# A change to a kernel

A Trainium2 kernel in Tile for eight cores. Each change is traced through the code before it is run; then its result is given, and at the end why.

## The inputs

From the reference program:

~~~python
kernel_name = 'mk_conv_seq_d2_conv_nchw64_1021e3'
~~~

The reference program's inputs, by name, type and shape, before any split over the cores:

~~~text
x: bfloat16 [16, 64, 64, 64]
L0_conv_conv_w1: bfloat16 [64, 64, 3, 3]
L0_conv_conv_b1: bfloat16 [64]
L0_conv_conv_w2: bfloat16 [64, 64, 3, 3]
L0_conv_conv_b2: bfloat16 [64]
L0_conv_in_proj_w: bfloat16 [64, 256]
L0_conv_conv1d_w: bfloat16 [128, 1, 4]
L0_conv_conv1d_b: bfloat16 [128]
L0_conv_x_proj_w: bfloat16 [128, 36]
L0_conv_dt_proj_w: bfloat16 [4, 128]
L0_conv_dt_proj_b: bfloat16 [128]
L0_conv_A_log: bfloat16 [128, 16]
L0_conv_D: bfloat16 [128]
L0_conv_out_proj_w: bfloat16 [128, 64]
L1_conv_w_cam: bfloat16 [64, 64]
L1_conv_w_q: bfloat16 [32, 64]
L1_conv_w_k: bfloat16 [32, 64]
L1_conv_w_v: bfloat16 [64, 64]
L1_conv_w_bn: bfloat16 [64, 128]
~~~

## The kernel

This version passes the check below.

~~~python
import concourse.bass as bass
import concourse.tile as tile
from concourse import mybir
from concourse.masks import make_identity
F32 = mybir.dt.float32
I32 = mybir.dt.int32
BF = mybir.dt.bfloat16
AF = mybir.ActivationFunctionType
ALU = mybir.AluOpType
AX = mybir.AxisListType
T = 1024
CHUNKS = (((0, 1024), (1024, 1024), (2048, 1024), (3072, 1024)),
          ((0, 1024), (1024, 1024), (2048, 1024), (3072, 512), (3584, 512)))
NS = 16
PIECES = (((0, 8),), ((0, 4), (4, 7), (7, 8)))
def input_shard_spec():
    return {"x": (("core_a", "core_b", "hbm"), None, None, None)}
def kernel(tc, ins, outs):
    nc = tc.nc
    out = outs[0]
    with tc.sbuf_pool(name="sb", bufs=1) as sb, tc.psum_pool(name="ps", bufs=1) as ps:
        K(tc, nc, ins, out, sb, ps).run()
class Im:
    pass
class InOrder:
    def __init__(self, tc, eng):
        self.tc, self.eng = tc, eng
    def __getattr__(self, name):
        f = getattr(self.eng, name)
        def g(*a, **k):
            return self.tc.keep_in_program_order(f(*a, **k))
        return g
class Engines:
    def __init__(self, tc, nc):
        self.dram_tensor = nc.dram_tensor
        for e in ("tensor", "vector", "scalar", "gpsimd", "sync"):
            setattr(self, e, InOrder(tc, getattr(nc, e)))
class K:
    def __init__(self, tc, nc, ins, out, sb, ps):
        self.tc, self.nc, self.ins, self.out, self.sb, self.ps = tc, Engines(tc, nc), ins, out, sb, ps
        self.raw = nc
        self.pw = {k[8:]: v for k, v in ins.items() if k.startswith("L0_conv_")}
        self.aw = {k[8:]: v for k, v in ins.items() if k.startswith("L1_conv_")}
        self.n = 0
    def t(self, shape, dt, tag, bufs=1):
        self.n += 1
        return self.sb.tile(shape, dt, name=f"{tag}_{self.n}", tag=tag, bufs=bufs)
    def big(self):
        self.n += 1
        return self.ps.tile([128, 1024], F32, name=f"big_{self.n}", tag="big", bufs=2)
    def yb(self):
        self.n += 1
        return self.ps.tile([128, 1024], F32, name=f"y_{self.n}", tag="y", bufs=1)
    def mm(self, shape=(128, 512), dt=F32):
        self.n += 1
        return self.ps.tile(list(shape), dt, name=f"m_{self.n}", tag="m", bufs=1)
    def av(self):
        self.n += 1
        return self.ps.tile([128, 512], F32, name=f"av_{self.n}", tag="av", bufs=1)
    def job(self, pe, evac, eng="v", first=True):
        self.mq[0 if first else 1].append((pe, evac, eng))
    def job_evac(self, eng="va"):
        if self.mp is not None and self.mp[2] in eng:
            ev, x, _ = self.mp
            self.mp = None
            ev(x)
            return True
        return False
    def job_start(self):
        if self.mp is None:
            for q in self.mq:
                if q:
                    pe, ev, e = q.pop(0)
                    self.mp = (ev, pe(), e)
                    return
    def later(self, d, f):
        assert d > 0
        self.misc.setdefault(self.hs + d, []).append(f)
    def run_misc(self):
        for f in self.misc.pop(self.hs, []):
            f()
        self.job_evac()
    def run(self):
        self.misc, self.hs = {}, 0
        self.hold, self.inflight = False, 0
        self.tail, self.sends, self.copies = False, [], []
        self.mq, self.mp = ([], []), None
        self.groups, self.units, self.cur_av, self.acc_ev = [], [], None, None
        self.t_dve = self.t_act = 0.0
        self.weights()
        self.conv_alloc()
        self.conv_weights(1)
        self.conv1(0, 16, True)
        self.conv1(16, 17, True)
        self.conv_weights(2)
        self.scan_weights()
        self.conv2(0, 16, True)
        im = [self.setup_image(0), self.setup_image(1)]
        self.pre([(im[0], 0)], [])
        steps = [(i, c, k) for i in range(2) for c in range(len(CHUNKS[i])) for k in range(NS // 2)]
        N = len(steps)
        def at(st, f):
            self.misc.setdefault(2 * st, []).append(f)
        at(-3, lambda: self.conv1(17, 33))
        at(-2, self.attn_weights)
        at(-1, lambda: self.conv2(16, 32))
        at(1, lambda: self.conv1(33, 49))
        at(3, lambda: self.pre([(im[0], 1)], [(im[0], 0), (im[0], 1)]))
        at(4, lambda: self.conv2(32, 48))
        at(5, lambda: self.conv1(49, 64))
        at(6, lambda: self.conv2(48, 64))
        at(8, lambda: self.pre([(im[0], 2), (im[1], 2)], [(im[0], 2), (im[1], 2)]))
        at(15, lambda: self.pre([(im[0], 3), (im[1], 3)], [(im[0], 3), (im[1], 3)]))
        at(19, lambda: self.pre([(im[1], 0), (im[1], 1)], [(im[1], 0), (im[1], 1)]))
        self.S = {}
        for s in range(-3, N + 2):
            if s + 3 < N:
                i, c, k = steps[s + 3]
                self.loads(s + 3, im[i], c, k)
            if 0 <= s + 2 < N:
                self.da(s + 2)
            for d in (1, 2):
                if 0 <= s + d < N and (s + d) % 4 == 3 == 2 * d - 1 or 0 <= s + d < N and d == 1 and (s + d) % 4 != 3:
                    self.dbu(s + d)
            for m in range(2):
                self.hs = 2 * s + m
                if 0 <= s < N:
                    self.scan1(s, m)
                self.run_misc()
                if 0 <= s < N:
                    f = self.S[s].n / T
                    self.fill((3.0 if s < 46 else 3.8) * f, 1.04 * f)
                self.job_start()
                while self.sends:
                    self.sends.pop(0)()
            if 0 <= s < N:
                self.hc(s)
            if 2 <= s <= N + 1:
                self.sums(s - 2)
                i, c, k = steps[s - 2]
                if k == NS // 2 - 1:
                    self.later(2, lambda i=i, c=c: self.post(im[i], c))
        for f in self.copies:
            f()
        self.tail = True
        while self.misc or self.work() or self.mp or any(self.mq):
            self.hs += 1
            self.run_misc()
            if self.work():
                self.unit()
            self.job_start()
            while self.sends:
                self.sends.pop(0)()
    def fill(self, dve, act):
        self.t_dve += dve
        self.t_act += act
        while self.work() and self.t_act + 0.9 <= self.t_dve:
            self.unit()
            self.t_act += 0.9
            if not self.job_evac("a"):
                self.job_start()
        if not self.work():
            self.t_act = max(self.t_act, self.t_dve)
    def weights(self):
        nc, t, pw, aw = self.nc, self.t, self.pw, self.aw
        self.xin = t([128, 64, 64], BF, "vT", 2)
        xf = self.ins["x"].rearrange("b c h w -> (b c) h w")
        self.wb, self.cw, self.cb, self.cbs = [], [], [], []
        for k in (1, 2):
            wb = t([128, 128, 9], BF, "h", 4)
            nc.vector.memset(wb[0:64, 64:128, :], 0.0)
            nc.vector.memset(wb[64:128, 0:64, :], 0.0)
            b0 = t([128, 1], BF, f"cb{k}b")
            self.wb.append((wb, b0))
        def conv_dma(k):
            wb, b0 = self.wb[k - 1]
            for im in range(2):
                (nc.scalar, nc.sync)[im].dma_start(
                    out=wb[64 * im:64 * im + 64, 64 * im:64 * im + 64, :].rearrange("p a b -> p (a b)"),
                    in_=pw[f"conv_w{k}"].rearrange("o i a b -> o (i a b)"))
            for im in range(2):
                nc.scalar.dma_start(out=b0[64 * im:64 * im + 64, :], in_=pw[f"conv_b{k}"][:].unsqueeze(1))
        conv_dma(1)
        nc.sync.dma_start(out=self.xin[:, 0:18, :], in_=xf[:, 0:18, :])
        conv_dma(2)
        D = self.D = {}
        def load(name, shape):
            if name not in D:
                D[name] = t(shape, BF, *{"c1": ("fw", 2), "wj": ("res", 2)}.get(name, (name,)))
            return nc.sync.dma_start
        for im in range(2):
            load("win", [128, 256])(out=D["win"][64 * im:64 * im + 64, :], in_=pw["in_proj_w"][:, :])
        load("xp", [128, 36])(out=D["xp"][:], in_=pw["x_proj_w"][:, :])
        load("dtw", [4, 128])(out=D["dtw"][:], in_=pw["dt_proj_w"][:, :])
        load("c1", [128, 128, 4])(out=D["c1"][:].rearrange("p d j -> p (d j)"),
             in_=pw["conv1d_w"].rearrange("d a j -> (d a j)").unsqueeze(0).broadcast_to([128, 512]))
        for name in ("conv1d_b", "dt_proj_b", "D"):
            load(name, [128, 1])(out=D[name][:], in_=pw[name][:].unsqueeze(1))
        alv = pw["A_log"].rearrange("(g d) n -> n d g", d=8)
        for n in range(NS):
            load("al", [128, NS])(out=D["al"][8 * n:8 * n + 8, :], in_=alv[n])
        for r0, r1 in ((18, 34), (34, 64)):
            nc.sync.dma_start(out=self.xin[:, r0:r1, :], in_=xf[:, r0:r1, :])
        load("wq", [32, 64])(out=D["wq"][:], in_=aw["w_q"][:, :])
        load("wk", [32, 64])(out=D["wk"][:], in_=aw["w_k"][:, :])
        load("wcam", [64, 64])(out=D["wcam"][:], in_=aw["w_cam"][:, :])
        load("wbn", [64, 128])(out=D["wbn"][:], in_=aw["w_bn"][:, :])
        load("wv", [128, 64])(out=D["wv"][64:128, :], in_=aw["w_v"][:, :])
        for im in range(2):
            load("wo", [128, 2, 64])(out=D["wo"][:, im, :], in_=pw["out_proj_w"][:, :])
        self.wo = D["wo"]
        idf = t([128, 128], F32, "idf")
        make_identity(self.raw, idf[:])
        idb = t([128, 128], BF, "idb")
        nc.vector.tensor_copy(idb[:], idf[:])
        self.idf, self.idb = idf, idb
    def conv_weights(self, k):
        nc, t = self.nc, self.t
        wb, b0 = self.wb[k - 1]
        wt = t([128, 9, 128], BF, f"cwt{k}")
        for n0, n1, tag in ((0, 5, "m"), (5, 9, "av")):
            p = self.ps.tile([128, 5, 128], BF, name=f"cwp{k}{n0}", tag=tag, bufs=1)
            for j in range(n0, n1):
                self.nc.tensor.transpose(p[:, j - n0, :], wb[:, :, j], self.idb[:])
            nc.vector.tensor_copy(wt[:, n0:n1, :], p[:, 0:n1 - n0, :])
        self.cw.append(wt)
        b1 = t([128, 1], F32, f"cb{k}f")
        nc.vector.tensor_copy(b1[:], b0[:])
        b2 = t([128, 1], F32, f"cb{k}s")
        nc.vector.tensor_scalar(b2[:], b1[:], 0.01, None, ALU.mult)
        self.cbs.append(b2)
        self.cb.append(b1)
    def scan_weights(self):
        nc, t, D = self.nc, self.t, self.D
        idf, idb = self.idf, self.idb
        self.win, self.xp = D["win"], D["xp"]
        p = self.mm((4, 128), BF)
        nc.tensor.transpose(p[:], self.xp[:, 0:4], idb[:])
        xpT = t([4, 128], BF, "xpT")
        nc.vector.tensor_copy(xpT[:], p[:])
        p = self.mm((128, 128))
        nc.tensor.matmul(p[:], xpT[:], D["dtw"][:], start=True, stop=True)
        self.wdt = t([128, 128], BF, "wdt")
        nc.vector.tensor_copy(self.wdt[:], p[:])
        wj = t([128, 4, 128], BF, "res", 2)
        for j in range(4):
            nc.vector.tensor_tensor(wj[:, j, :], self.win[:, 0:128], D["c1"][:, :, j], ALU.mult)
        self.wj = wj
        def vec(key):
            b1 = t([128, 1], F32, key + "f")
            nc.vector.tensor_copy(b1[:], D[key][:])
            return b1
        self.c1b = vec("conv1d_b")
        self.dtb = vec("dt_proj_b")
        Dv = vec("D")
        self.diagD = t([128, 128], BF, "diagD")
        nc.vector.tensor_scalar(self.diagD[:], idf[:], Dv[:], None, ALU.mult)
        i8 = t([128, 8], F32, "i8")
        nc.vector.tensor_reduce(i8[:], idf[:].rearrange("p (n d) -> p d n", d=8), axis=AX.X, op=ALU.add)
        self.sel = t([128, 4, 32], BF, "sel")
        nc.vector.memset(self.sel[:], 0.0)
        for r in range(4):
            nc.vector.tensor_copy(self.sel[:, r, 8 * r:8 * r + 8], i8[:])
        alf = t([128, NS], F32, "alf")
        nc.vector.tensor_scalar(alf[:], D["al"][:], 85.0, None, ALU.min)
        ae = t([128, NS], F32, "ae")
        nc.scalar.activation(ae[:], alf[:], AF.Exp)
        self.A = t([128, NS], F32, "A")
        nc.vector.tensor_scalar(self.A[:], ae[:], -1.0, None, ALU.mult)
    def attn_weights(self):
        nc, t, D = self.nc, self.t, self.D
        idf, idb = self.idf, self.idb
        p = self.mm((64, 64))
        nc.tensor.matmul(p[:], D["wq"][:], D["wk"][:], start=True, stop=True)
        self.gT = t([64, 2, 64], BF, "gT")
        nc.vector.tensor_copy(self.gT[:, 0, :], p[:])
        nc.vector.tensor_copy(self.gT[:, 1, :], p[:])
        ga = t([64, 64], F32, "gabs")
        g1 = t([64, 1], F32, "g1")
        nc.scalar.activation(ga[:], p[:], AF.Abs, accum_out=g1[:])
        p = self.mm((64, 64))
        nc.tensor.transpose(p[:], ga[:], idf[0:64, 0:64])
        g2 = t([64, 1], F32, "g2")
        nc.vector.tensor_reduce(g2[:], p[:], axis=AX.X, op=ALU.add)
        g3 = t([64, 1], F32, "g3")
        nc.vector.tensor_scalar(g3[:], g1[:], g2[:], 0.5, ALU.add, ALU.mult)
        self.gb = t([64, 128], F32, "gb")
        nc.vector.tensor_copy(self.gb[:], g3[:].to_broadcast([64, 128]))
        self.wvc = t([64, 128], BF, "wvc")
        p = self.mm((64, 64), BF)
        nc.tensor.transpose(p[:], D["wcam"][:], idb[0:64, 0:64])
        nc.vector.tensor_copy(self.wvc[:, 64:128], p[:])
        p = self.mm((128, 64), BF)
        nc.tensor.transpose(p[:], D["wbn"][:], idb[0:64, 0:64])
        self.wbnT = t([128, 64], BF, "wbnT")
        nc.vector.tensor_copy(self.wbnT[:], p[:])
        p = self.mm((64, 64))
        nc.tensor.matmul(p[:], D["wv"][64:128, :], self.wbnT[64:128, :], start=True, stop=True)
        nc.vector.tensor_copy(self.wvc[:, 0:64], p[:])
    def conv_alloc(self):
        self.y1 = self.t([128, 64, 64], BF, "vT", 2)
        self.y2 = self.t([128, 64, 64], BF, "xk", 2)
    def conv1(self, r0, r1, first=False):
        self.conv(self.xin, self.y1, 0, r0, r1, first)
    def conv2(self, r0, r1, first=False):
        self.conv(self.y1, self.y2, 1, r0, r1, first)
    def conv(self, src, dst, k, row0, row1, first):
        nc, t = self.nc, self.t
        taps = [(1, 1)] + [(a, b) for a in range(3) for b in range(3) if (a, b) != (1, 1)]
        p = self.big()
        for r0 in range(row0, row1, 8):
            r1 = min(r0 + 8, row1)
            off = 64 * (r0 - row0)
            po = p[:, off:off + 64 * (r1 - r0)].rearrange("p (r w) -> p r w", w=64)
            for q, (dy, dx) in enumerate(taps):
                lo = max(r0, 1 - dy)
                hi = min(r1, 65 - dy)
                wl, wh = max(0, 1 - dx), min(64, 65 - dx)
                self.nc.tensor.matmul(
                    po[:, lo - r0:hi - r0, wl:wh], self.cw[k][:, dy * 3 + dx, :],
                    src[:, lo + dy - 1:hi + dy - 1, wl + dx - 1:wh + dx - 1],
                    start=(q == 0), stop=(q == 8))
        if first:
            self.conv_evac(dst, k, row0, row1, p, first)
        else:
            self.later(1, lambda: self.conv_evac(dst, k, row0, row1, p, first))
    def conv_evac(self, dst, k, row0, row1, p, first):
        nc = self.nc
        x = p[:, 0:64 * (row1 - row0)]
        y = dst[:, row0:row1, :].rearrange("p r w -> p (r w)")
        if first:
            lo = self.t([128, T], F32, "qp", 2)
            nc.scalar.activation(lo[:, 0:64 * (row1 - row0)], x, AF.Identity, bias=self.cbs[k][:], scale=0.01)
            nc.vector.scalar_tensor_tensor(y, x, self.cb[k][:], lo[:, 0:64 * (row1 - row0)], ALU.add, ALU.max)
        else:
            nc.scalar.activation(y, x, AF.Identity, bias=self.cb[k][:])
            z = self.t([128, T], BF, "x1", 1)[:, 0:64 * (row1 - row0)]
            nc.vector.tensor_scalar(z, y, 0.01, None, ALU.mult)
            nc.vector.tensor_tensor(y, y, z, ALU.max)
            self.t_act += 1.0
    def setup_image(self, i):
        t = self.t
        im = Im()
        im.i = i
        im.u, im.zs, im.dr, im.acc = {}, {}, {}, {}
        im.xk = None
        im.carry = t([128, NS], BF, "carry", 2)
        im.xm = im.res = im.mc = None
        im.done, im.stored, im.mine = [], [], {}
        return im
    def pre(self, us_of, zs_of):
        nc, t = self.nc, self.t
        H = (slice(0, 512), slice(512, 1024))
        us = {}
        self.flush()
        def store(im, name, c, src, rows, eng=nc.scalar):
            d = nc.dram_tensor(f"{name}_{im.i}_{c}", [rows, T], BF)
            eng.dma_start(out=d[:, :], in_=src[:])
            im.dr.setdefault(c, {})[name] = d
        def project(group, w, taps):
            ps = [self.big() for _ in group]
            for q in range(2):
                for n, j in enumerate(taps):
                    for (im, c), p in zip(group, ps):
                        pt = slice(64 * im.i, 64 * im.i + 64)
                        y = self.y2[pt].rearrange("p r w -> p (r w)")
                        s0 = c * T + 512 * q
                        sh = 3 - j
                        lo = max(s0, sh)
                        nc.tensor.matmul(p[:, 512 * q + lo - s0:512 * q + 512], w(pt, j), y[:, lo - sh:s0 + 512 - sh],
                                         start=(n == 0), stop=(n == len(taps) - 1))
            return ps
        for g in range(0, len(us_of), 2):
            for (im, c), p in zip(us_of[g:g + 2], project(us_of[g:g + 2], lambda pt, j: self.wj[pt, j, :], (3, 2, 1, 0))):
                us[im.i, c] = t([128, T], BF, "u", 2)
                nc.scalar.activation(us[im.i, c][:], p[:], AF.Silu, bias=self.c1b[:])
        for g in range(0, len(zs_of), 2):
            for (im, c), p in zip(zs_of[g:g + 2], project(zs_of[g:g + 2], lambda pt, j: self.win[pt, 128:256], (3,))):
                z = t([128, T], BF, "zs", 2)
                nc.scalar.activation(z[:], p[:], AF.Silu)
                store(im, "zs", c, z, 128)
        for im, c in us_of:
            u = us[im.i, c]
            de = t([128, T], BF, "de", 2)
            p = self.big()
            for q in range(2):
                nc.tensor.matmul(p[:, H[q]], self.wdt[:], u[:, H[q]], start=True, stop=True)
            nc.scalar.activation(de[:], p[:], AF.Softplus, bias=self.dtb[:])
            store(im, "de", c, de, 128)
            bcs = t([32, T], BF, "bcs", 2)
            p = self.big()
            for q in range(2):
                nc.tensor.matmul(p[0:32, H[q]], self.xp[:, 4:36], u[:, H[q]], start=True, stop=True)
            nc.scalar.activation(bcs[:], p[0:32, :], AF.Copy)
            store(im, "bc", c, bcs, 32)
            du = t([128, T], BF, "du", 2)
            first = c == 0 and im.i == 0
            eng = nc.vector if first else nc.gpsimd
            eng.tensor_tensor(du[:], de[:], u[:], ALU.mult)
            store(im, "du", c, du, 128, nc.sync if first else nc.gpsimd)
            store(im, "u", c, u, 128)
        self.t_act += 2.9 * len(us_of) + len(zs_of) + 3.9
    def loads(self, s, im, c, k):
        nc, t = self.nc, self.t
        o = Im()
        self.S[s] = o
        t0, n = CHUNKS[im.i][c]
        o.im, o.c, o.k, o.n = im, c, k, n
        dr = im.dr[t0 // T]
        ts = slice(t0 % T, t0 % T + n)
        de, du, bc = dr["de"], dr["du"], dr["bc"]
        if k == 0:
            im.br = t([128, T], BF, "br", 2)
            im.cr = t([128, T], BF, "cr", 2)
            nc.sync.dma_start(out=im.br[:, 0:n], in_=bc[0:16, ts].unsqueeze(1).broadcast_to([16, 8, n]))
            nc.sync.dma_start(out=im.cr[:, 0:n], in_=bc[16:32, ts].unsqueeze(1).broadcast_to([16, 8, n]))
        if k == 2:
            im.u[c] = t([128, T], BF, "ul", 2)
            nc.sync.dma_start(out=im.u[c][:, 0:n], in_=dr["u"][:, ts])
        if k == 7:
            im.zs[c] = t([128, T], BF, "zl", 2)
            nc.sync.dma_start(out=im.zs[c][:, 0:n], in_=dr["zs"][:, ts])
        o.br, o.cr = im.br, im.cr
        dev = de[:, ts].rearrange("(j r d) t -> r d j t", r=4, d=8)
        duv = du[:, ts].rearrange("(j r d) t -> r d j t", r=4, d=8)
        r, jj = k // 2, k % 2
        o.dl = t([128, 2, T], BF, "dl", 3)
        o.db = t([128, 2, T], BF, "db", 4)
        for tile_, view in ((o.dl, dev), (o.db, duv)):
            for m in range(2):
                nc.sync.dma_start(out=tile_[:, m, 0:n],
                                  in_=view[r][:, 2 * jj + m, :].unsqueeze(0).broadcast_to([16, 8, n]))
    def dbu(self, s):
        o = self.S[s]
        n = o.n
        eng = self.nc.gpsimd if s % 4 == 3 else self.nc.vector
        eng.tensor_tensor(o.db[:, :, 0:n], o.db[:, :, 0:n], o.br[:, 0:n].unsqueeze(1).to_broadcast([128, 2, n]),
                          ALU.mult)
    def da(self, s):
        o = self.S[s]
        o.da = []
        for m in range(2):
            g = 4 * (2 * (o.k % 2) + m) + o.k // 2
            d = self.t([128, T], F32, "da", 6)
            self.nc.scalar.activation(d[:, 0:o.n], o.dl[:, m, 0:o.n], AF.Exp, scale=self.A[:, g:g + 1])
            o.da.append(d)
    def scan1(self, s, m):
        nc = self.nc
        o = self.S[s]
        if m == 0:
            o.h = self.t([128, 2, T], BF, "h", 4)
        g = 2 * o.k + m
        init = 0.0 if o.c == 0 else o.im.carry[:, g:g + 1]
        nc.vector.tensor_tensor_scan(o.h[:, m, 0:o.n], o.da[m][:, 0:o.n], o.db[:, m, 0:o.n], init, ALU.mult, ALU.add)
    def hc(self, s):
        nc = self.nc
        o = self.S[s]
        n = o.n
        if o.c < len(CHUNKS[o.im.i]) - 1:
            nc.gpsimd.tensor_copy(o.im.carry[:, 2 * o.k:2 * o.k + 2].unsqueeze(2), o.h[:, :, n - 1:n])
        nc.gpsimd.tensor_tensor(o.h[:, :, 0:n], o.h[:, :, 0:n], o.cr[:, 0:n].unsqueeze(1).to_broadcast([128, 2, n]),
                                ALU.mult)
    def sums(self, s):
        nc = self.nc
        o = self.S.pop(s)
        im, c = o.im, o.c
        r, jj = o.k // 2, o.k % 2
        if o.k == 0:
            im.py = self.yb()
            for q in range(o.n // 512):
                nc.tensor.matmul(im.py[:, 512 * q:512 * q + 512], self.diagD[:], im.u[c][:, 512 * q:512 * q + 512],
                                 start=True, stop=False)
        for q in range(o.n // 512):
            for m in range(2):
                j = 2 * jj + m
                nc.tensor.matmul(im.py[32 * j:32 * j + 32, 512 * q:512 * q + 512], self.sel[:, r, :],
                                 o.h[:, m, 512 * q:512 * q + 512], start=False, stop=(r == 3),
                                 tile_position=(0, 32 * j))
    def post(self, im, c):
        nc, t = self.nc, self.t
        t0, n = CHUNKS[im.i][c]
        nq = n // 512
        sl = slice(t0, t0 + n)
        H = (slice(0, 512), slice(512, 1024))
        eng = "a" if im.i == 0 else "v"
        yg = t([128, T], BF, "yg", 1)
        nc.vector.tensor_tensor(yg[:, 0:n], im.py[:, 0:n], im.zs[c][:, 0:n], ALU.mult)
        x1 = t([128, T], BF, "x1", 1)
        if im.xk is None:
            im.xk = t([128, 4096], BF, "xk", 2)
            im.qp = t([128, 4096], BF, "qp", 2)
            im.vT = t([128, 32, 192], BF, "vT", 2)
            nc.gpsimd.memset(im.vT[:, :, 64:128], 1.0)
        def out_proj(q):
            def pe():
                p = self.mm()
                self.nc.tensor.matmul(p[:], self.wo[:].rearrange("p a b -> p (a b)"), yg[:, H[q]], start=True, stop=True)
                return p
            def evac(p):
                self.evac(im, x1[:, H[q]], p[:])
                if q == nq - 1:
                    self.later(2 if im.i == 0 else 1, bound)
            self.job(pe, evac, eng)
        def bound():
            xm = t([64, 1], F32, "xm", 4)
            nc.vector.tensor_reduce(xm[:], x1[0:64, 0:n], axis=AX.X, op=ALU.max, apply_absolute_value=True)
            if im.xm is not None:
                xn = t([64, 1], F32, "xm", 4)
                nc.vector.tensor_tensor(xn[:], xm[:], im.xm[:], ALU.max)
                xm = xn
            im.xm = xm
            if c == 0:
                im.x1d = nc.dram_tensor(f"x1_{im.i}", [64, 4096], BF)
            nc.sync.dma_start(out=im.x1d[:, sl], in_=x1[0:64, 0:n])
            x2 = t([64, 1], F32, "x2", 2)
            nc.vector.tensor_tensor(x2[:], xm[:], xm[:], ALU.mult)
            def pe():
                p = self.mm((128, 1))
                self.nc.tensor.matmul(p[:], self.gb[:], x2[:], start=True, stop=True)
                return p
            def evac(p):
                s = t([128, 1], F32, "s", 2)
                nc.vector.tensor_scalar(s[:], p[:], 30.0, None, ALU.is_le)
                im.s = s
                nc.vector.tensor_scalar(im.xk[:, sl], x1[:, 0:n], s[:], None, ALU.mult)
                for q in range(nq):
                    qproj(q)
                for h in range(nq):
                    values(h)
                if t0 + n == 4096:
                    self.fallback(im)
            self.later(1, lambda: self.job(pe, evac))
        def qproj(q):
            def pe():
                p = self.mm()
                self.nc.tensor.matmul(p[:], self.gT[:].rearrange("p a b -> p (a b)"), x1[0:64, H[q]], start=True, stop=True)
                return p
            def evac(p):
                dst = im.qp[:, t0 + 512 * q:t0 + 512 * q + 512]
                if im.i == 0:
                    self.nc.scalar.activation(dst, p[:], AF.Copy, scale=im.s[:])
                    self.t_act += 0.5
                else:
                    nc.vector.tensor_scalar(dst, p[:], im.s[:], None, ALU.mult)
            self.job(pe, evac, eng)
        def values(h):
            m0 = t0 // 128 + 4 * h
            def pe():
                p = self.mm()
                for q in range(4):
                    m = m0 + q
                    self.nc.tensor.matmul(p[:, 128 * q:128 * q + 128], im.xk[0:64, 128 * m:128 * m + 128], self.wvc[:],
                             start=True, stop=True)
                return p
            def evac(p):
                dst = im.vT[:, m0:m0 + 4, :].rearrange("p a (b e) -> p a b e", b=3)[:, :, 0:3:2, :]
                self.evac(im, dst, p[:].rearrange("p (a b e) -> p a b e", a=4, b=2))
                if h == nq - 1:
                    self.extend(im, c)
            self.job(pe, evac, eng)
        for q in range(nq):
            out_proj(q)
    def evac(self, im, dst, src):
        if im.i == 0:
            self.nc.scalar.activation(dst, src, AF.Copy)
            self.t_act += 0.5
        else:
            self.nc.vector.tensor_copy(dst, src)
    def extend(self, im, c):
        t0, n = CHUNKS[im.i][c]
        k1 = (t0 + n) // 128
        pending = {g[1]: g for g in self.groups if g[0] is im}
        for qb in range(k1 // 4):
            if qb in pending:
                pending[qb][3] = k1
            else:
                self.groups.append([im, qb, 0 if qb >= t0 // 512 else t0 // 128, k1])
        if k1 == 32:
            self.groups.sort(key=lambda g: (g[0].i, g[1]) if g[0] is im else (g[0].i, 0))
    def work(self):
        return self.units or self.groups
    def peek(self, j):
        while len(self.units) <= j and self.groups:
            im, qb, m0, m1 = self.groups.pop(0)
            self.units += [[im, qb, m, m == m0, m == m1 - 2, None] for m in range(m0, m1, 2)]
        return self.units[j] if j < len(self.units) else None
    def energy(self, u):
        if u is None or u[5] is not None:
            return
        im, qb, m = u[0:3]
        u[5] = p = self.big()
        self.inflight += 1
        for g in range(2):
            self.nc.tensor.matmul(p[:, 512 * g:512 * g + 512],
                                  im.xk[64 * g:64 * g + 64, 128 * (m + g):128 * (m + g) + 128],
                                  im.qp[64 * g:64 * g + 64, 512 * qb:512 * qb + 512], start=True, stop=True)
    def unit(self):
        nc, t = self.nc, self.t
        u = self.peek(0)
        im, qb, m, first, end, _ = u
        self.energy(u)
        if not self.hold:
            self.energy(self.peek(1))
        pt = t([128, 1024], BF, "P", 3)
        nc.scalar.activation(pt[:], u[5][:], AF.Exp)
        self.inflight -= 1
        if not self.hold:
            self.energy(self.peek(2))
        if self.acc_ev is not None:
            self.acc_ev()
            self.acc_ev = None
        if first:
            self.cur_av = self.av()
        po = self.cur_av
        for g in range(2):
            nc.tensor.matmul(po[:], im.vT[:, m + g, 0:128], pt[:, 512 * g:512 * g + 512],
                             start=(first and g == 0), stop=(end and g == 1))
        self.units.pop(0)
        if end:
            def ev():
                a = t([128, 512], F32, "acc", 9)
                nc.scalar.activation(a[:], po[:], AF.Copy)
                self.t_act += 0.48
                def add():
                    if qb in im.acc:
                        (nc.vector if self.tail else nc.gpsimd).tensor_tensor(a[:], a[:], im.acc[qb][:], ALU.add)
                    im.acc[qb] = a
                    if m == 30:
                        im.done.append(qb)
                        if im.mc is not None:
                            self.finals(im)
                self.later(1, add)
            if not self.work():
                ev()
            else:
                self.acc_ev = ev
    def channel(self, im):
        nc, t = self.nc, self.t
        e0 = t([64, 64], F32, "ce0", 2)
        e = t([64, 64], F32, "ce", 2)
        sm = t([64, 1], F32, "csm", 2)
        nm = t([64, 1], F32, "cnm", 2)
        def energy():
            p = self.mm((64, 64))
            for m in range(32):
                self.nc.tensor.matmul(p[:], im.vT[:, m, 128:192], im.vT[:, m, 128:192], start=(m == 0), stop=(m == 31))
            return p
        def rowmax(p):
            mx = t([64, 1], F32, "cmx", 2)
            nc.vector.tensor_copy(e0[:], p[:])
            nc.vector.tensor_reduce(mx[:], e0[:], axis=AX.X, op=ALU.max)
            nc.vector.tensor_scalar(nm[:], mx[:], -1.0, None, ALU.mult)
            self.later(2, lambda: self.nc.scalar.activation(e[:], e0[:], AF.Exp, bias=nm[:], accum_out=sm[:]))
            self.later(3, normalise)
        def normalise():
            r = t([64, 1], F32, "crc", 2)
            nc.vector.reciprocal(r[:], sm[:])
            at = t([64, 64], BF, "cat", 2)
            nc.vector.tensor_scalar(at[:], e[:], r[:], None, ALU.mult)
            def pe():
                p = self.mm((64, 64))
                self.nc.tensor.matmul(p[:], at[:], self.wbnT[0:64, :], start=True, stop=True)
                return p
            def evac(p):
                im.mc = t([64, 64], BF, "mc", 2)
                nc.vector.tensor_copy(im.mc[:], p[:])
                self.finals(im)
            self.later(1, lambda: self.job(pe, evac))
        self.job(energy, rowmax)
    def finals(self, im):
        done, im.done = im.done, []
        for n, qb in enumerate(done):
            self.later(n + 1, lambda qb=qb: self.final(im, qb))
    def final(self, im, qb):
        nc, t = self.nc, self.t
        a = im.acc[qb]
        r = t([64, 512], F32, "fr", 1)
        nc.vector.reciprocal(r[:], a[64:128, :])
        w = t([64, 512], BF, "fw", 2)
        (nc.vector if self.tail else nc.gpsimd).tensor_tensor(w[:], a[0:64, :], r[:], ALU.mult)
        def pe1():
            pf = self.mm((64, 512))
            qs = slice(512 * qb, 512 * qb + 512)
            nc.tensor.matmul(pf[:], im.mc[:], im.xk[0:64, qs], start=True, stop=False)
            nc.tensor.matmul(pf[:], self.idb[0:64, 0:64], im.xk[0:64, qs], start=False, stop=False)
            nc.tensor.matmul(pf[:], self.idb[0:64, 0:64], w[:], start=False, stop=True)
            return pf
        def evac1(pf):
            im.res = t([64, 512], BF, "res", 2)
            r0, c0 = 64 * (qb // 2 % 2), 512 * (qb % 2)
            nc.vector.scalar_tensor_tensor(im.res[:], pf[:], im.s[0:64, :], im.slow[qb // 4][r0:r0 + 64, c0:c0 + 512],
                                           ALU.mult, ALU.add)
            for b0, b1 in PIECES[im.i]:
                if b0 <= qb < b1:
                    if (b0, b1) not in im.mine:
                        im.mine[b0, b1] = nc.dram_tensor(f"mine_{im.i}_{b0}", [64, 512 * (b1 - b0)], BF)
                    nc.sync.dma_start(out=im.mine[b0, b1][:, 512 * (qb - b0):512 * (qb - b0) + 512], in_=im.res[:])
                    im.stored.append(qb)
                    if all(q in im.stored for q in range(b0, b1)):
                        self.sends.append(lambda: self.send(im, b0, b1))
                    break
        self.later(1, lambda: self.job(pe1, evac1, first=False))
    def send(self, im, b0, b1):
        nc = self.raw
        from concourse.kernels.custom_comms.mesh import tile_mesh_allgather_device
        mine = im.mine[b0, b1]
        w = 512 * (b1 - b0)
        ev = nc.dram_tensor(f"every_{im.i}_{b0}", [8, 64, w], BF)
        tile_mesh_allgather_device(self.tc, ev[:, :, :], mine[:, :], replica_groups=[list(range(8))])
        o = self.out.rearrange("(r i) c h w -> r i c (h w)", i=2)[:, im.i, :, 512 * b0:512 * b1]
        if self.tail:
            nc.gpsimd.dma_start(out=o, in_=ev[:, :, :])
        else:
            self.copies.append(lambda: self.nc.gpsimd.dma_start(out=o, in_=ev[:, :, :]))
    def flush(self):
        self.hold = True
        while self.inflight:
            self.unit()
            self.t_act += 0.9
        self.hold = False
    def fallback(self, im):
        tc, nc, t = self.tc, self.raw, self.t
        im.slow = [t([128, 1024], BF, "du", 2) for _ in range(2)]
        for x in im.slow:
            self.nc.gpsimd.memset(x[:], 0.0)
        si = t([1, 1], I32, "si", 2)
        self.nc.vector.tensor_copy(si[:], im.s[0:1, :])
        def load():
            im.safe = nc.values_load(si[:], min_val=0, max_val=1)
        def branch():
            self.flush()
            if self.mp is not None:
                self.job_evac()
            with tc.If(im.safe < 1):
                self.true_max(im)
            self.later(1, lambda: self.channel(im))
        self.later(2, load)
        self.later(4, branch)
    def true_max(self, im):
        tc, nc, t = self.tc, self.raw, self.t
        X = [t([64, 1024], BF, ("u", "zs")[b // 2], 2) for b in range(4)]
        for b in range(4):
            nc.sync.dma_start(out=X[b][:], in_=im.x1d[:, 1024 * b:1024 * b + 1024])
        vS = [t([128, 16, 64], BF, "de", 2) for _ in range(2)]
        cS = [t([128, 16, 64], BF, "bcs", 2) for _ in range(2)]
        for m in range(32):
            if m % 4 == 0:
                p = self.mm()
            nc.tensor.matmul(p[:, 128 * (m % 4):128 * (m % 4) + 128], X[m // 8][:, 128 * (m % 8):128 * (m % 8) + 128],
                             self.wvc[:], start=True, stop=True)
            if m % 4 == 3:
                pv = p[:].rearrange("p (a e) -> p a e", a=4)
                ms = slice(m % 16 - 3, m % 16 + 1)
                nc.vector.tensor_copy(vS[m // 16][:, ms, :], pv[:, :, 0:64])
                nc.vector.tensor_copy(cS[m // 16][:, ms, :], pv[:, :, 64:128])
        p = self.mm((64, 64))
        for m in range(32):
            nc.tensor.matmul(p[:], cS[m // 16][:, m % 16, :], cS[m // 16][:, m % 16, :], start=(m == 0), stop=(m == 31))
        mx = t([64, 1], F32, "cmx", 2)
        nc.vector.tensor_reduce(mx[:], p[:], axis=AX.X, op=ALU.max)
        nm = t([64, 1], F32, "cnm", 2)
        nc.vector.tensor_scalar(nm[:], mx[:], -1.0, None, ALU.mult)
        e = t([64, 64], F32, "ce", 2)
        sm = t([64, 1], F32, "csm", 2)
        nc.scalar.activation(e[:], p[:], AF.Exp, bias=nm[:], accum_out=sm[:])
        r = t([64, 1], F32, "crc", 2)
        nc.vector.reciprocal(r[:], sm[:])
        at = t([64, 64], BF, "cat", 2)
        nc.vector.tensor_scalar(at[:], e[:], r[:], None, ALU.mult)
        p = self.mm((64, 64))
        nc.tensor.matmul(p[:], at[:], self.wbnT[0:64, :], start=True, stop=True)
        mc = t([64, 64], BF, "smc")
        nc.vector.tensor_copy(mc[:], p[:])
        qs = t([64, 128], BF, "sq")
        mx4 = t([128, 4], F32, "smx")
        nmx = t([128, 1], F32, "snm")
        sums = t([128, 4], F32, "ssum")
        rs = t([128, 1], F32, "srs")
        acc = t([128, 64], F32, "sacc")
        w = t([128, 64], BF, "sw")
        P = t([128, 1024], BF, "P", 3)
        PT = t([128, 8, 128], BF, "P", 3)
        for b in range(4):
            with tc.For_i(0, 1024, 128) as i:
                xq = X[b][:, bass.ds(i, 128)]
                p = self.mm((64, 128))
                nc.tensor.matmul(p[:], self.gT[:, 0, :], xq, start=True, stop=True)
                nc.vector.tensor_copy(qs[:], p[:])
                def energy(mb):
                    p = self.big()
                    for h in range(2):
                        nc.tensor.matmul(p[:, 512 * h:512 * h + 512], qs[:], X[mb][:, 512 * h:512 * h + 512],
                                         start=True, stop=True)
                    return p
                for mb in range(4):
                    p = energy(mb)
                    nc.vector.tensor_reduce(mx4[:, mb:mb + 1], p[:], axis=AX.X, op=ALU.max)
                nc.vector.tensor_reduce(nmx[:], mx4[:], axis=AX.X, op=ALU.max)
                nc.vector.tensor_scalar(nmx[:], nmx[:], -1.0, None, ALU.mult)
                for mb in range(4):
                    p = energy(mb)
                    nc.scalar.activation(P[:], p[:], AF.Exp, bias=nmx[:], accum_out=sums[:, mb:mb + 1])
                    p = self.mm((128, 8, 128), BF)
                    for j in range(8):
                        nc.tensor.transpose(p[:, j, :], P[:, 128 * j:128 * j + 128], self.idb[:])
                    nc.vector.tensor_copy(PT[:], p[:])
                    p = self.mm((128, 64))
                    for j in range(8):
                        nc.tensor.matmul(p[:], PT[:, j, :], vS[mb // 2][:, 8 * (mb % 2) + j, :], start=(j == 0),
                                         stop=(j == 7))
                    if mb == 0:
                        nc.vector.tensor_copy(acc[:], p[:])
                    else:
                        nc.vector.tensor_tensor(acc[:], p[:], acc[:], ALU.add)
                nc.vector.tensor_reduce(rs[:], sums[:], axis=AX.X, op=ALU.add)
                nc.vector.reciprocal(rs[:], rs[:])
                nc.vector.tensor_scalar(w[:], acc[:], rs[:], None, ALU.mult)
                p = self.mm((64, 128))
                nc.tensor.matmul(p[:], w[:], self.idb[:], start=True, stop=False)
                nc.tensor.matmul(p[:], mc[:], xq, start=False, stop=False)
                nc.tensor.matmul(p[:], self.idb[0:64, 0:64], xq, start=False, stop=True)
                r0 = 64 * (b % 2)
                nc.vector.tensor_copy(im.slow[b // 2][r0:r0 + 64, bass.ds(i, 128)], p[:])
~~~

## The check

Each version is built for the chip and then run in the instruction-level simulator with its race detector on. The run must end, and the outputs must be finite and agree with the reference within bounds. A version can fail by a data race, a semaphore race, a deadlock, NaN or inf, wrong values, a read of memory that it has not written, or a refusal by the build. The simulator fills memory that was never written with NaN and refuses most reads of bytes that still belong to an earlier tile. Tile gives a tile its slot at its first write; tiles of one tag take their slots in the order in which the code first writes them, while other ready work may be reordered; a deadlock over slots is found when the kernel is built.

## Change 1, to the kernel above

~~~diff
--- before.py
+++ after.py
@@ -82,7 +82,7 @@
         self.job_evac()
     def run(self):
         self.misc, self.hs = {}, 0
-        self.hold, self.inflight = False, 0
+        self.hold, self.inflight, self.block = False, 0, False
         self.tail, self.sends, self.copies = False, [], []
         self.mq, self.mp = ([], []), None
         self.groups, self.units, self.cur_av, self.acc_ev = [], [], None, None
@@ -96,22 +96,22 @@
         self.scan_weights()
         self.conv2(0, 16, True)
         im = [self.setup_image(0), self.setup_image(1)]
-        self.pre([(im[0], 0)], [])
+        self.pre([(im[0], 0)], [], True)
         steps = [(i, c, k) for i in range(2) for c in range(len(CHUNKS[i])) for k in range(NS // 2)]
         N = len(steps)
         def at(st, f):
             self.misc.setdefault(2 * st, []).append(f)
         at(-3, lambda: self.conv1(17, 33))
-        at(-2, self.attn_weights)
-        at(-1, lambda: self.conv2(16, 32))
+        at(0, lambda: self.conv2(16, 32))
         at(1, lambda: self.conv1(33, 49))
+        at(2, self.attn_weights)
         at(3, lambda: self.pre([(im[0], 1)], [(im[0], 0), (im[0], 1)]))
         at(4, lambda: self.conv2(32, 48))
         at(5, lambda: self.conv1(49, 64))
-        at(6, lambda: self.conv2(48, 64))
-        at(8, lambda: self.pre([(im[0], 2), (im[1], 2)], [(im[0], 2), (im[1], 2)]))
+        at(7, lambda: self.pre([(im[0], 2), (im[1], 2)], [(im[0], 2), (im[1], 2)]))
+        at(9, lambda: self.conv2(48, 64))
         at(15, lambda: self.pre([(im[0], 3), (im[1], 3)], [(im[0], 3), (im[1], 3)]))
-        at(19, lambda: self.pre([(im[1], 0), (im[1], 1)], [(im[1], 0), (im[1], 1)]))
+        at(23, lambda: self.pre([(im[1], 0), (im[1], 1)], [(im[1], 0), (im[1], 1)]))
         self.S = {}
         for s in range(-3, N + 2):
             if s + 3 < N:
@@ -154,7 +154,7 @@
     def fill(self, dve, act):
         self.t_dve += dve
         self.t_act += act
-        while self.work() and self.t_act + 0.9 <= self.t_dve:
+        while self.work() and not self.block and self.t_act + 0.9 <= self.t_dve:
             self.unit()
             self.t_act += 0.9
             if not self.job_evac("a"):
@@ -334,9 +334,11 @@
             nc.vector.scalar_tensor_tensor(y, x, self.cb[k][:], lo[:, 0:64 * (row1 - row0)], ALU.add, ALU.max)
         else:
             nc.scalar.activation(y, x, AF.Identity, bias=self.cb[k][:])
-            z = self.t([128, T], BF, "x1", 1)[:, 0:64 * (row1 - row0)]
-            nc.vector.tensor_scalar(z, y, 0.01, None, ALU.mult)
-            nc.vector.tensor_tensor(y, y, z, ALU.max)
+            def leak():
+                z = self.t([128, T], BF, "x1", 1)[:, 0:64 * (row1 - row0)]
+                nc.vector.tensor_scalar(z, y, 0.01, None, ALU.mult)
+                nc.vector.tensor_tensor(y, y, z, ALU.max)
+            self.later(2, leak)
             self.t_act += 1.0
     def setup_image(self, i):
         t = self.t
@@ -348,15 +350,18 @@
         im.xm = im.res = im.mc = None
         im.done, im.stored, im.mine = [], [], {}
         return im
-    def pre(self, us_of, zs_of):
+    def pre(self, us_of, zs_of, first=False):
         nc, t = self.nc, self.t
         H = (slice(0, 512), slice(512, 1024))
         us = {}
         self.flush()
         def store(im, name, c, src, rows, eng=nc.scalar):
             d = nc.dram_tensor(f"{name}_{im.i}_{c}", [rows, T], BF)
-            eng.dma_start(out=d[:, :], in_=src[:])
             im.dr.setdefault(c, {})[name] = d
+            if first:
+                eng.dma_start(out=d[:, :], in_=src)
+            else:
+                self.later(3, lambda: nc.sync.dma_start(out=d[:, :], in_=src))
         def project(group, w, taps):
             ps = [self.big() for _ in group]
             for q in range(2):
@@ -370,36 +375,45 @@
                         nc.tensor.matmul(p[:, 512 * q + lo - s0:512 * q + 512], w(pt, j), y[:, lo - sh:s0 + 512 - sh],
                                          start=(n == 0), stop=(n == len(taps) - 1))
             return ps
-        for g in range(0, len(us_of), 2):
-            for (im, c), p in zip(us_of[g:g + 2], project(us_of[g:g + 2], lambda pt, j: self.wj[pt, j, :], (3, 2, 1, 0))):
+        pu = project(us_of, lambda pt, j: self.wj[pt, j, :], (3, 2, 1, 0))
+        def rest():
+            for (im, c), p in zip(us_of, pu):
                 us[im.i, c] = t([128, T], BF, "u", 2)
                 nc.scalar.activation(us[im.i, c][:], p[:], AF.Silu, bias=self.c1b[:])
-        for g in range(0, len(zs_of), 2):
-            for (im, c), p in zip(zs_of[g:g + 2], project(zs_of[g:g + 2], lambda pt, j: self.win[pt, 128:256], (3,))):
+            for (im, c), p in zip(zs_of, project(zs_of, lambda pt, j: self.win[pt, 128:256], (3,))):
                 z = t([128, T], BF, "zs", 2)
                 nc.scalar.activation(z[:], p[:], AF.Silu)
-                store(im, "zs", c, z, 128)
-        for im, c in us_of:
-            u = us[im.i, c]
-            de = t([128, T], BF, "de", 2)
+                store(im, "zs", c, z[:], 128)
+            for im, c in us_of:
+                u = us[im.i, c]
+                de = t([128, T], BF, "de", 2)
+                p = self.big()
+                for q in range(2):
+                    nc.tensor.matmul(p[:, H[q]], self.wdt[:], u[:, H[q]], start=True, stop=True)
+                nc.scalar.activation(de[:], p[:], AF.Softplus, bias=self.dtb[:])
+                store(im, "de", c, de[:], 128)
+                du = t([128, T], BF, "du", 2)
+                eng = nc.vector if first else nc.gpsimd
+                eng.tensor_tensor(du[:], de[:], u[:], ALU.mult)
+                store(im, "du", c, du[:], 128, nc.sync)
+            bcs = t([64, T], BF, "bcs", 2)
             p = self.big()
             for q in range(2):
-                nc.tensor.matmul(p[:, H[q]], self.wdt[:], u[:, H[q]], start=True, stop=True)
-            nc.scalar.activation(de[:], p[:], AF.Softplus, bias=self.dtb[:])
-            store(im, "de", c, de, 128)
-            bcs = t([32, T], BF, "bcs", 2)
-            p = self.big()
-            for q in range(2):
-                nc.tensor.matmul(p[0:32, H[q]], self.xp[:, 4:36], u[:, H[q]], start=True, stop=True)
-            nc.scalar.activation(bcs[:], p[0:32, :], AF.Copy)
-            store(im, "bc", c, bcs, 32)
-            du = t([128, T], BF, "du", 2)
-            first = c == 0 and im.i == 0
-            eng = nc.vector if first else nc.gpsimd
-            eng.tensor_tensor(du[:], de[:], u[:], ALU.mult)
-            store(im, "du", c, du, 128, nc.sync if first else nc.gpsimd)
-            store(im, "u", c, u, 128)
-        self.t_act += 2.9 * len(us_of) + len(zs_of) + 3.9
+                for n, (im, c) in enumerate(us_of):
+                    nc.tensor.matmul(p[32 * n:32 * n + 32, H[q]], self.xp[:, 4:36], us[im.i, c][:, H[q]], start=True,
+                                     stop=True, tile_position=(0, 32 * n))
+            m = 32 * len(us_of)
+            nc.scalar.activation(bcs[0:m, :], p[0:m, :], AF.Copy)
+            for n, (im, c) in enumerate(us_of):
+                store(im, "bc", c, bcs[32 * n:32 * n + 32, :], 32)
+                store(im, "u", c, us[im.i, c][:], 128)
+            self.t_act += 2 * len(us_of) + len(zs_of) + 0.9 + 3.9
+            self.block = False
+        if first:
+            rest()
+        else:
+            self.block = True
+            self.later(1, rest)
     def loads(self, s, im, c, k):
         nc, t = self.nc, self.t
         o = Im()
@@ -409,18 +423,12 @@
         dr = im.dr[t0 // T]
         ts = slice(t0 % T, t0 % T + n)
         de, du, bc = dr["de"], dr["du"], dr["bc"]
-        if k == 0:
-            im.br = t([128, T], BF, "br", 2)
-            im.cr = t([128, T], BF, "cr", 2)
-            nc.sync.dma_start(out=im.br[:, 0:n], in_=bc[0:16, ts].unsqueeze(1).broadcast_to([16, 8, n]))
-            nc.sync.dma_start(out=im.cr[:, 0:n], in_=bc[16:32, ts].unsqueeze(1).broadcast_to([16, 8, n]))
         if k == 2:
             im.u[c] = t([128, T], BF, "ul", 2)
             nc.sync.dma_start(out=im.u[c][:, 0:n], in_=dr["u"][:, ts])
         if k == 7:
             im.zs[c] = t([128, T], BF, "zl", 2)
             nc.sync.dma_start(out=im.zs[c][:, 0:n], in_=dr["zs"][:, ts])
-        o.br, o.cr = im.br, im.cr
         dev = de[:, ts].rearrange("(j r d) t -> r d j t", r=4, d=8)
         duv = du[:, ts].rearrange("(j r d) t -> r d j t", r=4, d=8)
         r, jj = k // 2, k % 2
@@ -430,6 +438,13 @@
             for m in range(2):
                 nc.sync.dma_start(out=tile_[:, m, 0:n],
                                   in_=view[r][:, 2 * jj + m, :].unsqueeze(0).broadcast_to([16, 8, n]))
+            if k == 0 and tile_ is o.dl:
+                im.br = t([128, T], BF, "br", 2)
+                nc.sync.dma_start(out=im.br[:, 0:n], in_=bc[0:16, ts].unsqueeze(1).broadcast_to([16, 8, n]))
+        if k == 0:
+            im.cr = t([128, T], BF, "cr", 2)
+            nc.sync.dma_start(out=im.cr[:, 0:n], in_=bc[16:32, ts].unsqueeze(1).broadcast_to([16, 8, n]))
+        o.br, o.cr = im.br, im.cr
     def dbu(self, s):
         o = self.S[s]
         n = o.n
@@ -619,11 +634,13 @@
         if end:
             def ev():
                 a = t([128, 512], F32, "acc", 9)
-                nc.scalar.activation(a[:], po[:], AF.Copy)
+                old = im.acc.get(qb)
+                r = a[:].bitcast(BF)[:, 0:512] if m == 30 else a[:]
+                nc.scalar.activation(r if old is None else a[:], po[:], AF.Copy)
                 self.t_act += 0.48
                 def add():
-                    if qb in im.acc:
-                        (nc.vector if self.tail else nc.gpsimd).tensor_tensor(a[:], a[:], im.acc[qb][:], ALU.add)
+                    if old is not None:
+                        (nc.vector if self.tail else nc.gpsimd).tensor_tensor(r, a[:], old[:], ALU.add)
                     im.acc[qb] = a
                     if m == 30:
                         im.done.append(qb)
@@ -673,17 +690,26 @@
             self.later(n + 1, lambda qb=qb: self.final(im, qb))
     def final(self, im, qb):
         nc, t = self.nc, self.t
-        a = im.acc[qb]
-        r = t([64, 512], F32, "fr", 1)
-        nc.vector.reciprocal(r[:], a[64:128, :])
-        w = t([64, 512], BF, "fw", 2)
-        (nc.vector if self.tail else nc.gpsimd).tensor_tensor(w[:], a[0:64, :], r[:], ALU.mult)
+        a = im.acc[qb][:].bitcast(BF)
+        w = [None]
+        def pe0():
+            p = self.mm((128, 4, 128), BF)
+            for j in range(4):
+                nc.tensor.transpose(p[:, j, :], a[:, 128 * j:128 * j + 128], self.idb[:])
+            return p
+        def evac0(p):
+            r = t([128, 4], F32, "fr", 2)
+            nc.vector.reciprocal(r[:], p[:, :, 64])
+            w[0] = t([128, 4, 64], BF, "fw", 2)
+            nc.vector.tensor_tensor(w[0][:], p[:, :, 0:64], r[:].unsqueeze(2).to_broadcast([128, 4, 64]), ALU.mult)
+            self.later(1, lambda: self.job(pe1, evac1))
         def pe1():
             pf = self.mm((64, 512))
             qs = slice(512 * qb, 512 * qb + 512)
             nc.tensor.matmul(pf[:], im.mc[:], im.xk[0:64, qs], start=True, stop=False)
             nc.tensor.matmul(pf[:], self.idb[0:64, 0:64], im.xk[0:64, qs], start=False, stop=False)
-            nc.tensor.matmul(pf[:], self.idb[0:64, 0:64], w[:], start=False, stop=True)
+            for j in range(4):
+                nc.tensor.matmul(pf[:, 128 * j:128 * j + 128], w[0][:, j, :], self.idb[:], start=False, stop=(j == 3))
             return pf
         def evac1(pf):
             im.res = t([64, 512], BF, "res", 2)
@@ -699,7 +725,7 @@
                     if all(q in im.stored for q in range(b0, b1)):
                         self.sends.append(lambda: self.send(im, b0, b1))
                     break
-        self.later(1, lambda: self.job(pe1, evac1, first=False))
+        self.job(pe0, evac0, first=False)
     def send(self, im, b0, b1):
         nc = self.raw
         from concourse.kernels.custom_comms.mesh import tile_mesh_allgather_device
~~~

### Trace

1. Hunks in order.
- `run` gains `self.block`. The first `pre` gets `first=True`. The `at` table moves conv2(16,32) to 0, attn_weights to 2, the third `pre` to 7, conv2(48,64) to 9 and the last `pre` to 23.
- `fill` is gated by `block`.
- `conv_evac` delays the leaky step by two half-steps (tag x1).
- `pre` projects u at once into `big` and delays everything else by `later(1, rest)`. Its stores are delayed by `later(3, ...)` and go on the sync queue. `bcs` becomes [64, T].
- `loads` reorders br and cr.
- `unit` captures `old` and writes a bf16 view of `acc`.
- `final` transposes `acc` on TensorE (tags m, fr, fw).

2. Convolution order in half-steps `hs = 2*s + m`. conv1(17,33) is at -6, its evac at -5 and its leak at -3. conv2(16,32) at 0 reads y1 rows 15 to 32, so it comes after the leak. Its own evac is at 1 and its leak at 3, and `pre` of chunk 1 at 6 reads y2 rows 15 to 31. conv1(33,49) at 2 leaks at 5, and conv2(32,48) runs at 8. That one leaks at 11, and the `pre` at 14 reads rows up to 47. conv1(49,64) at 10 leaks at 13, and conv2(48,64) runs at 18. It leaks at 21, and the `pre` of chunk 3 is at 30. Every reader comes after its leak.

3. attn_weights at hs 4 defines `wvc`, `gT` and `gb`. The first `post` comes from step 7 through `sums` at s = 9, so these names exist in time.

4. `big` has two slots. With two images, `pu` holds both from hs 14 to 15. Could another `big` be requested between them? `flush` empties `inflight`, `block` keeps `fill` from `unit`, and no conv is scheduled at 14 or 15. In `rest`, the Silu reads of `pu` are written before the z projection. This closes with `self.block = False`.

5. Now the stores. `store` puts the DRAM name into `im.dr` at once, but off the first call it only does `self.later(3, lambda: nc.sync.dma_start(out=d[:, :], in_=src))`. Question: is every store issued before `loads` reads that tensor?
- The first `pre` stores immediately, so chunk 0's de, du, bc and u are written before the loop.
- `pre` at step 3 has key 2*3 = 6. `later(1, rest)` puts `rest` at hs 7 (s = 3, m = 1). Inside it `self.hs` is 7, so the stores have key 10, which is s = 5, m = 0.

6. The readers use `if s + 3 < N: ... self.loads(s + 3, ...)`, which stands at the top of an iteration, before the `for m` loop that calls `run_misc`.
- At s = 4, `loads(7)` has i = 0, c = 0, k = 7. The branch `if k == 7` issues `nc.sync.dma_start(out=im.zs[c][:, 0:n], in_=dr["zs"][:, ts])`. `dr["zs"]` for chunk 0 exists as a name since hs 7, so there is no KeyError, but its store is at hs 10, one step later.
- At s = 5, `loads(8)` has c = 1, k = 0. It reads de_0_1, du_0_1 and bc_0_1. Their stores are popped by `run_misc` at hs 10, inside the same iteration but after `loads`.

So zs_0_0, and all of step 8's inputs, are read in program order before anything has written them.

7. Could ordering rescue this? Dependencies follow the order in which instructions are traced: the load is seen with no earlier writer, and the later store is only a write after that read. Both are on `nc.sync`, wrapped by `keep_in_program_order`, so the load is also issued first. The tracked dependency holds the store behind the load, so this is no race but a read of unwritten DRAM on every schedule. Before the change, `eng.dma_start` stood inside `store`, at hs 6, ahead of both loads.

8. Would the values matter? zs_0_0 multiplies `im.py` in `post` of chunk 0, and de_0_1 feeds the Exp in `da(8)`. Both reach real work.

9. The other `pre` calls. At 7: rest at 15, stores at 18 (s = 9). Chunk 2 of image 0 starts at step 16, loaded at s = 13, and zs of chunk 2 is loaded later still. At 15: stores at 34 (s = 17), loads(24) at s = 21. At 23: stores at 50 (s = 25), loads(32) for image 1 at s = 29. For zs of image 0 chunk 1, the store is at hs 10 and loads(15) at s = 12. Only the `pre` at 3 is late.

10. bcs: the second matmul writes p[32:64] with `tile_position=(0, 32 * n)`, which matches its output partition. The bank is shared with n = 0 but in another quadrant, and the PSUM page of the Trainium skill gives zero regions per bank and quadrant. ScalarE reads p[0:m] only, which is all written.

11. `unit`: for m == 30 with `old` set, the add writes bf16 element i at byte 2i while reading byte 4i, so an ascending stream does not overtake its reads. With `old` None, only the bf16 half is written, and `final` reads columns 0:512 of the bitcast, the same bytes. `old` is captured at `ev` while the earlier `add` is one half-step after its own `ev`. Groups of one qb are normally separated by other qb's or an `extend`, so this looks safe.

12. `final`: transposing `a` gives queries on partitions. Column 64 holds the sum from the ones in vT. p is [128,4,128] bf16, 1 KiB, one bank. A transpose output has `a`'s dtype, bf16, and runs are even. w[:, j, :] against `idb` adds [64,128] blocks after the first start=True matmul has set the bits across 512 columns. Legal.

13. Slots: u, zs, de and du have two each. The stores at hs 10 are written before the `rest` at 15, which reuses their slots, so no cycle shows. `loads(7)` waits on nothing from the late store.

14. Weighing: steps 5 to 7 give a certain fault on every schedule. The first is zs_0_0 in loads(7), then de, du and bc of chunk 1 in loads(8). The forecast is a read of DRAM never written. The simulator's NaN fill would also carry it as NaN, so a NaN report is the nearest alternative. No deadlock or refusal was found ahead of it.

Verdict before the run: it reads memory that it has not written, or goes out of bounds (chance of passing: 4 in 100).

### Result

The version produced NaN or inf.

~~~text
concourse.bass_interp.WorkerFailure: Worker process crashed during simulation: 1 (exit code 1), 2 (exit code 1), 3 (exit code 1), 4 (exit code 1), 5 (exit code 1), 6 (exit code 1), 7 (exit code 1), 8 (exit code 1)
Worker 1 raised bass_rust.NonfiniteError: zs_0_0 has 131072 nan elements, 100%
(The other workers' errors are in this exception's `raised`, and on stderr.)
~~~

## Trying a fix

Steps 5 to 7 found it. The message's zs_0_0 is chunk 0's tensor: 128 rows by T = 1024 gives its 131072 NaN elements. A repair must issue the stores of the `pre` at step 3 before loads(7); moving that call cannot, since conv2(16, 32) leaks at half-step 3.

~~~diff
--- before.py
+++ after.py
@@ -106,5 +106,5 @@
         at(1, lambda: self.conv1(33, 49))
         at(2, self.attn_weights)
-        at(3, lambda: self.pre([(im[0], 1)], [(im[0], 0), (im[0], 1)]))
+        at(3, lambda: self.pre([(im[0], 1)], [(im[0], 0), (im[0], 1)], wait=0))
         at(4, lambda: self.conv2(32, 48))
         at(5, lambda: self.conv1(49, 64))
@@ -351,5 +351,5 @@
         im.done, im.stored, im.mine = [], [], {}
         return im
-    def pre(self, us_of, zs_of, first=False):
+    def pre(self, us_of, zs_of, first=False, wait=3):
         nc, t = self.nc, self.t
         H = (slice(0, 512), slice(512, 1024))
@@ -362,5 +362,10 @@
                 eng.dma_start(out=d[:, :], in_=src)
             else:
-                self.later(3, lambda: nc.sync.dma_start(out=d[:, :], in_=src))
+                def put():
+                    nc.sync.dma_start(out=d[:, :], in_=src)
+                if wait:
+                    self.later(wait, put)
+                else:
+                    put()
         def project(group, w, taps):
             ps = [self.big() for _ in group]
~~~

With `wait=0` the stores are written at half-step 7, before loads(7) and loads(8), so both have a writer to wait for. The other calls keep 3 half-steps and are early enough. The sync queue may wait for `du` on GpSimd, but only for earlier code, so no cycle appears. Remaining risks are what the NaN hid: the overlapping bf16 write into `acc`, `old` captured before an earlier `add`, and the transposes in `final`. Chance of passing: 84 in 100.

The patched version passed the check.

The run confirms that this fault is gone and that none hidden behind it shows; the patched version was not run on a chip. The patch cures it, giving up the deferral at one call. Two claims in the text before the patch are too strong. Of this call's stores, only `zs_0_0` has to precede `loads(7)`; the first others needed are for `loads(8)`. And the leak at 3 leaves half-step 4 open: moving alone fails because the store would fall at 8.

## Why change 1 failed

Dependencies follow the order in which the code issues the instructions: a load waits only for writes issued ahead of it. That rule is Tile's tracking of accesses. The name in `im.dr` protects nothing, because it is registered at once. Before the change, the store issued inside `store` protected the load.

A chip would be harmed too (not run): load and store both sit on `nc.sync` in program order, so `post` would multiply `im.py` by stale DRAM bytes.

The trace in hindsight. The forecast of a failure was right, and for the real cause, but the verdict's class was not the one reported: the check reported NaN, which step 14 gave only as the nearest alternative to a read of unwritten memory. Steps 5 and 6 decided it and hold on a recount, as do step 9's stores at 18, 34 and 50 and the conv times of step 2.

Step 11 rested on a guess about how groups of one `qb` are spaced ("this looks safe"). The patched version keeps those lines and passed, which shows it for the simulated run only. Step 6's second late read, of chunk 1 in `loads(8)`, is absent from the patched version, since those stores now fall at hs 7. Step 7's claim of no race agrees with the message.

To carry over. When a store is deferred by a step count but its DRAM name is registered at once, recompute the half-step of each deferred store and compare it with the earliest prefetching load that looks the name up, including loads issued at the top of an iteration.
